# A change to a kernel

A Trainium2 kernel in raw Bass. Each change is traced through the code before it is run; then its result is given, and at the end why.

## The inputs

From the reference program:

~~~python
kernel_name = 'mk_gnn_resnorm_d2_gnn_r8_3cdf98'
~~~

The reference program's inputs, by name, type and shape:

~~~text
x: float32 [12500, 256]
src: int32 [200000]
dst: int32 [200000]
edge_type_64: int32 [200000]
L0_gnn_query_emb: float32 [256]
L0_gnn_Wq: float32 [256, 256]
L0_gnn_bq: float32 [256]
L0_gnn_Wk: float32 [256, 256]
L0_gnn_bk: float32 [256]
L0_gnn_Wv: float32 [256, 256]
L0_gnn_bv: float32 [256]
L0_gnn_rel_w: float32 [64, 64]
L0_gnn_Wo: float32 [256, 256]
L0_gnn_bo: float32 [256]
L0_gnn_gamma: float32 [256]
L0_gnn_beta: float32 [256]
L1_gnn_W1: float32 [256, 256]
L1_gnn_b1: float32 [256]
L1_gnn_W2: float32 [256, 256]
L1_gnn_b2: float32 [256]
L1_gnn_wa1: float32 [256]
L1_gnn_ba1: float32 [1]
L1_gnn_wa2: float32 [256]
L1_gnn_ba2: float32 [1]
~~~

## The kernel

This version passes the check below. Parts that the changes do not touch are left out, as marked.

~~~python
import concourse.bass as bass
from concourse import mybir
from contextlib import ExitStack
fp32 = mybir.dt.float32
bf16 = mybir.dt.bfloat16
i32 = mybir.dt.int32
u8 = mybir.dt.uint8
ALU = mybir.AluOpType
ACT = mybir.ActivationFunctionType
AX = mybir.AxisListType
P = 128
N = 12500
E = 200000
D = 256
H = 4
DH = D // H
R = 64
NB = -(-N // P)
LAST_ROWS = N - (NB - 1) * P
T = -(-E // P)
U = 4
V = 4
TURN = U * V
LAG = 2
RING = 32
LANDING = RING // U
TG = -(-T // U)
# ... lines 28 to 33 stand in the diff
X_RING = 6
DEEP = 10
G = -(-(T + NB - 1) // TURN) * V
QUARTER = G // 4
S = G * U
BANKS = -(-S // 512)
C = S // P
AW = D + H
XW = D + 4
LOGN = 18
FREE = 11
F = (1 << LOGN) // P
NODE_BITS = 14
NODE_MASK = (1 << NODE_BITS) - 1
KEY_BIAS = 1 << 30
# ... lines 49 to 63 stand in the diff
class Serial:
    def __init__(self, eng, sem, per_loop=0):
        self.eng, self.sem, self.per_loop, self.n, self.turn = eng, sem, per_loop, 0, 0
    def __call__(self, ins):
        self.n += 1
        ins.then_inc(self.sem, 1)
        self.eng.wait_ge(self.sem, self.turn + self.n)
    def enter(self, i, per_turn):
        self.turn, self.start, self.per = i * per_turn, self.n, per_turn
    def leave(self, turns):
        assert self.n - self.start == self.per, (self.n, self.start, self.per)
        self.n, self.turn = self.start + self.per * turns, 0
def block_pairs(eng, body):
    body(0, 0)
    body(1, 1)
    with eng.Fori(1, NB // 2 - 1) as i:
        body(2 * i, 0)
# ... lines 81 to 91 left out
def skewed(eng, stages, step=None):
    deepest = max(lag for lag, _ in stages)
    first = -(-(deepest + 4) // 4) * 4
    last = first + (NB - 1 - first) // 4 * 4
    def turn(i, w):
# ... lines 97 to 99 left out
    for i in range(first):
        turn(i, i % 4)
    with eng.Fori(first // 4, last // 4) as i:
        if step:
            step.enter(i - first // 4, step.per_loop)
        for w in range(4):
            turn(4 * i + w, w)
        if step:
            step.leave(last // 4 - first // 4)
    for i in range(last, NB + deepest):
        turn(i, i % 4)
def rows_of(b):
    return LAST_ROWS if isinstance(b, int) and b == NB - 1 else P
def blocks_of(nc, eng, places, g):
    at = (g % QUARTER) * U
    return nc.values_load_multi_w_load_instructions(
        places[g // QUARTER * 32:g // QUARTER * 32 + 1, at:at + U], engines=[eng.engine], min_val=0, max_val=NB - 1,
        skip_runtime_bounds_check_because="the merged order of tiles and blocks ends at the last block")[1]
def slots_of(nc, eng, slots, g):
    at = (g % QUARTER) * U
    return nc.values_load_multi_w_load_instructions(
        slots[g // QUARTER * 32:g // QUARTER * 32 + 1, at:at + U], engines=[eng.engine], min_val=0, max_val=RING - 1,
        skip_runtime_bounds_check_because="the numbers were cut to the ring's size")[1]
def gnn_kernel(nc, x, src, dst, edge_type, query, wq, bq, wk, bk, wv, bv, rel_w, wo, bo, gamma, beta,
               w1, b1, w2, b2, wa1, ba1, wa2, ba2, out):
    with ExitStack() as ctx:
        def sb(name, shape, dt=fp32):
            return ctx.enter_context(nc.sbuf_tensor(name, shape, dt))
# ... lines 128 to 130 left out
        t["kv_rows"] = dram("kv_rows", (N, 2 * D))
        t["v_edges"] = dram("v_edges", (S * P, D))
        t["xj_rows"] = dram("xj_rows", (N, XW))
        t["what_rows"] = dram("what_rows", (G, 2, IDS, P), u8)
        t["local0_in"] = dram("local0_in", (P, S))
        t["a1_rows"] = dram("a1_rows", (S, P))
        t["sorted_keys"] = dram("sorted_keys", (1 << LOGN,), i32)
        t["node_tab"] = sb("node_tab", [P, NB * AW])
        t["ident"] = sb("ident", [P, P])
        t["ident_h"] = sb("ident_h", [P, P], bf16)
        t["iota"] = sb("iota", [P, P])
        t["ones"] = sb("ones", [P, P])
# ... lines 143 to 145 left out
        with ExitStack() as layer0:
            t["other0"] = layer0.enter_context(nc.sbuf_tensor("other0", [P, S], i32))
            t["places0"] = layer0.enter_context(nc.sbuf_tensor("places0", [P, S // 4], i32))
            t["score"] = layer0.enter_context(nc.sbuf_tensor("score", [P, S * H], fp32))
            t["keys"] = [layer0.enter_context(nc.sbuf_tensor(f"keys{u}", [P, F], i32)) for u in range(2)]
            t["two_signs"] = layer0.enter_context(nc.sbuf_tensor("two_signs", [P, 8], fp32))
            t["local0"] = t["keys"][0][:, 0:S].bitcast(fp32)
# ... lines 153 to 157 left out
        t["other1"] = sb("other1", [P, S], i32)
        t["local1"] = sb("local1", [P, S])
        t["places1"] = sb("places1", [P, S // 4], i32)
        t["block_hot"] = sb("block_hot", [P, S])
        t["step_id"], t["tile_base"] = sb("step_id", [P, S // 4], i32), sb("tile_base", [P, C])
# ... lines 163 to 169 left out
def project(nc, t, query, wq, bq, wk, bk, wv, bv):
    x, tab, ident, ones = t["x"], t["node_tab"], t["ident"], t["ones"]
    with ExitStack() as ctx:
        def sb(name, shape, dt=fp32):
            return ctx.enter_context(nc.sbuf_tensor(name, shape, dt))
        def pb(name, shape):
            return [ctx.enter_context(nc.psum_tensor(f"{name}{u}", shape, fp32)) for u in range(2)]
        def sem(name):
            t["spent"].append(ctx.enter_context(nc.semaphore(name)))
            return t["spent"][-1]
# ... lines 180 to 187 left out
        ps_xt, ps_q, ps_kv = pb("ps_xt", [P, 2, P]), pb("ps_node_q", [P, D]), pb("ps_node_kv", [P, 2 * D])
# ... lines 189 to 193 left out
        full_p = E // F
        even_p = full_p // 32 * 32
        rest = E - full_p * F
        block = ctx.enter_context(nc.Block())
        @block.sync
        def _(sp):
# ... lines 200 to 209 left out
            for n, a in enumerate((bq, bk, bv)):
                sp.dma_start(b_wide[:, n * D:(n + 1) * D], a.partition_broadcast(P)).then_inc(biases_in, 16)
            sp.wait_ge(pads_set, 1)
            for n, a in enumerate((t["src"], t["dst"])):
                sp.dma_start(keys[n][0:even_p, :], a[0:even_p * F].rearrange("(p f) -> p f", f=F)).then_inc(keys_in, 16)
                sp.dma_start(keys[n][even_p:full_p, :], a[even_p * F:full_p * F].rearrange("(p f) -> p f", f=F)).then_inc(keys_in, 16)
                sp.dma_start(keys[n][full_p:full_p + 1, 0:rest],
                             a[full_p * F:E].rearrange("(p f) -> p f", p=1)).then_inc(keys_in, 16)
# ... lines 218 to 227 left out
        def _(pool):
            step = Serial(pool, pool_step)
            for m, base in ((t["ident"], 0.0), (t["ident_h"], 0.0)):
# ... lines 231 to 234 left out
            step(nc.gpsimd.memset(keys[0][96:P, :], PAD_NODE))
            nc.gpsimd.memset(keys[1][96:P, :], 0).then_inc(pads_set, 1)
            pool.wait_ge(pads_set, 1)
            step(nc.gpsimd.memset(ones[:, :], 1.0))
# ... lines 239 to 245 left out
        def _(act):
# ... lines 247 to 249 left out
            for b in range(NB):
# ... lines 251 to 253 left out
                for c in range(2):
                    last = nc.scalar.activation(enh[b % 2][:, c, :], ps_xt[b % 2][:, c, :], ACT.Identity, bias=q01[:, c:c + 1])
                last.then_inc(enh_ready, 1)
                if b == 0:
                    act.wait_ge(biases_in, 3 * 16)
                    nc.scalar.mul(b_wide[:, 0:D], b_wide[:, 0:D], float(DH) ** -0.5).then_inc(bias_ready, 1)
        @block.tensor
        def _(pe):
            def transpose(b):
                pe.wait_ge(x_loaded[b % 4], 16 * (b // 4 + 1))
                if b >= 2:
                    pe.wait_ge(enh_ready, b - 1)
                for c in range(2):
                    last = nc.tensor.transpose(ps_xt[b % 2][:, c, :], x_in[b % 4][:, c * P:(c + 1) * P], ident[:, :])
                last.then_inc(xt_ready, 1)
# ... lines 269 to 271 left out
            for b in range(NB):
# ... lines 273 to 282 left out
                for c in range(2):
                    last = nc.tensor.matmul(ps_q[b % 2][:, :], enh[b % 2][:, c, :], w_qkv[:, c, 0:D], start=(c == 0), stop=(c == 1))
                last.then_inc(q_done, 1)
        @block.vector
        def _(dve):
            pair = [keys[0][:, :].bitcast(fp32), keys[1][:, :].bitcast(fp32)]
            def sort():
# ... lines 290 to 292 left out
                dve.tensor_scalar(keys[0][:, :], keys[0][:, :], NODE_BITS, KEY_BIAS, ALU.logical_shift_left, ALU.bitwise_or).then_inc(key_step, 1)
# ... lines 294 to 305 left out
                for k in range(1, FREE + 1):
# ... lines 307 to 314 left out
                    dve.tensor_scalar(v, v, -1.0, None, ALU.mult).then_inc(key_step, 1)
                    done += 1
                    yield
                    if k == FREE:
                        dve.wait_ge(key_step, done)
                        dve.tensor_scalar(z, z, sign[:, 0:1], None, ALU.mult).then_inc(key_step, 1)
                        done += 1
                        yield
                    for j in range(k - 1, -1, -1):
                        a, b = (v.rearrange("p (n two d) -> p n two d", two=2, d=1 << j) for v in (pair[now], pair[1 - now]))
                        dve.wait_ge(key_step, done)
                        dve.tensor_tensor(b[:, :, 0, :], a[:, :, 0, :], a[:, :, 1, :], ALU.min)
                        yield
# ... lines 328 to 330 left out
                        yield
                assert now == MERGES[0][1]
# ... lines 333 to 336 left out
            for b in range(NB):
# ... lines 338 to 340 left out
                dve.tensor_tensor(kv_out[b % 4][:, :], ps_kv[b % 2][:, :], b_wide[:, D:3 * D], ALU.add).then_inc(kv_ready, 1)
# ... lines 342 to 344 left out
                dve.scalar_tensor_tensor(tab[:, b * AW:b * AW + D], ps_q[b % 2][:, :], float(DH) ** -0.5, b_wide[:, 0:D],
                                         ALU.mult, ALU.add).then_inc(q_kept, 1)
# ... lines 347 to 351 left out
def build_steps(nc, t, layer):
    with ExitStack() as ctx:
        def sb(name, shape, dt=fp32):
            return ctx.enter_context(nc.sbuf_tensor(f"{name}_{layer}", shape, dt))
        def sem(name):
            t["spent"].append(ctx.enter_context(nc.semaphore(f"{name}_{layer}")))
            return t["spent"][-1]
        names = (("dst", "src", "edge_type"), ("key",))[layer]
        other, places = t[f"other{layer}"], t[f"places{layer}"]
        local = t["local1"] if layer else sb("local_made", [P, S])
        raw = {n: t["score"][:, k * S:(k + 1) * S].bitcast(i32).rearrange("q (c e) -> q c e", e=P) for k, n in enumerate(names)}
        node = sb("sorted_src", [P, C, P], i32) if layer else raw["dst"]
        arrays = [node, raw["key"]] if layer else [node, raw["src"], raw["edge_type"]]
# ... lines 365 to 369 left out
        before = sb("before", [P, C, 2, P], bf16)
        hit = sb("hit", [P, C, 2, P])
        what = None if layer else sb("what", [P, 2, S], bf16)
        turned_what = None if layer else sb("turned_what", [P, 2, C, P], u8)
# ... lines 374 to 385 left out
        full_c = T // P
# ... lines 387 to 391 left out
        def _(sp):
            if layer:
                sp.dma_start(raw["key"][:, :, :], t["sorted_keys"][0:C * P * P].rearrange("(c q e) -> q c e", q=P, e=P))\
# ... lines 395 to 409 left out
            for half in range(2):
                for k in range(U):
                    sp.dma_start(by_chunk[:, :, half, k, :], turned_what[k::U, 0, :, :]).then_inc(stored, 16)
            sp.wait_ge(what_copied, 2)
            for half in range(2):
                for j in range(PAIRS):
                    sp.dma_start(by_chunk[:, :, half, U + j, :], turned_what[2 * j + half::U, 1, :, :]).then_inc(stored, 16)
            sp.wait_ge(stored, (1 + 2 * IDS) * 16)
        @block.gpsimd
        def _(pool):
            step = Serial(pool, pool_step)
            if layer == 0:
                for n, pad in zip(names, (PAD_NODE, 0, 0)):
# ... lines 423 to 432 left out
            if layer:
                step(nc.gpsimd.iota(t["step_id"][:, :], [[1, S // 4]], base=0, channel_multiplier=S // 4 // 32))
# ... lines 435 to 437 left out
        def _(act):
            if layer == 0:
                act.wait_ge(edges_in, loads * 16)
                for a in arrays[1:]:
                    nc.scalar.copy(a[:, :, :].bitcast(fp32), a[:, :, :]).then_inc(far_ready, 1)
            for n, (v, chunks) in enumerate(fills):
                if v > 0:
                    into = what[:, 1, :] if v == 2 else other
                    act.wait_ge(val_ready, n + 1)
                    nc.scalar.copy(into[:, chunks[0] * P:(chunks[-1] + 1) * P].rearrange("p (c s) -> p c s", s=P),
# ... lines 448 to 450 left out
            if layer == 0:
                act.wait_ge(what_turned, 1)
                nc.scalar.activation(turned_what[:, 0, :, :], ps_what[:, 0, 0:C, :], ACT.Copy, bias=1.0).then_inc(what_copied, 1)
                act.wait_ge(what_turned, 2)
                act.wait_ge(odd_set, 1)
                nc.scalar.activation(turned_what[:, 1, :, :], ps_what[:, 1, 0:C, :], ACT.Identity, bias=odd[:, 0:1]).then_inc(what_copied, 1)
        @block.vector
        def _(dve):
# ... lines 459 to 461 left out
            if layer:
                step(dve.tensor_scalar(node[:, :, :], raw["key"][:, :, :], NODE_BITS, NODE_MASK,
                                       ALU.logical_shift_right, ALU.bitwise_and))
            step(dve.tensor_scalar(last_block[:, :], node[:, :, P - 1], 7, None, ALU.logical_shift_right))
            step(dve.tensor_scalar(tile_end[:, :, 1], last_block[:, :], partition[:, 0:1], None, ALU.add))
            step(dve.tensor_scalar(tile_end[:, 1:C, 0], tile_end[:, 0:C - 1, 1], -float(P), None, ALU.add))
            dve.tensor_tensor(before.rearrange("q c k s -> q (c k) s"), t["iota"][:, :].unsqueeze(1).broadcast_to([P, 2 * C, P]),
                              tile_end[:, :, :].rearrange("q c k -> q (c k)").unsqueeze(2).broadcast_to([P, 2 * C, P]), ALU.is_gt)\
                .then_inc(before_ready, 1)
            step(dve.tensor_copy(node[:, :, :].bitcast(fp32), node[:, :, :]))
            if layer:
                step(dve.tensor_scalar(raw["key"][:, :, :], raw["key"][:, :, :], NODE_MASK, None, ALU.bitwise_and))
                step(dve.tensor_copy(raw["key"][:, :, :].bitcast(fp32), raw["key"][:, :, :]))
# ... lines 475 to 478 left out
            step(dve.tensor_tensor(block_row[:, :, :], iota_p[:, :].unsqueeze(1).broadcast_to([P, C, P]), ps_tile[:, 0:C, :],
# ... lines 480 to 484 left out
            for quarter in range(4):
                step(dve.tensor_copy(places[32 * quarter:32 * quarter + 1, :],
                                     row[32 * quarter:32 * quarter + 1, quarter * S // 4:(quarter + 1) * S // 4]))
            for n, (v, chunks) in enumerate(fills):
                if v == 0:
                    dve.wait_ge(val_ready, n + 1)
                    dve.scalar_tensor_tensor(local[:, chunks[0] * P:(chunks[-1] + 1) * P].rearrange("p (c s) -> p c s", s=P),
                                             block_row[:, chunks[0]:chunks[-1] + 1, :], -float(P),
                                             ps_val[n % BANKS][:, 0:len(chunks), :], ALU.mult, ALU.add).then_inc(val_left[n % BANKS], 1)
            for k in range(BANKS):
                dve.wait_ge(val_left[k], len(range(k, len(fills), BANKS)))
            if layer == 0:
# ... lines 497 to 500 left out
                dve.tensor_scalar(odd[:, :], odd_bits[:, :], float(R), 1.0, ALU.mult, ALU.add).then_inc(odd_set, 1)
        @block.tensor
        def _(pe):
# ... lines 504 to 513 left out
            for n, (v, chunks) in enumerate(fills):
                if n >= BANKS:
                    pe.wait_ge(val_left[n % BANKS], n // BANKS)
                for c in chunks:
                    if layer and v:
                        last = nc.tensor.transpose(ps_val[n % BANKS][:, c - chunks[0], :], arrays[v][:, c, :].bitcast(fp32), t["ident"][:, :])
                        continue
                    near = [c - 1, c] if c else [c]
                    for a in near:
                        last = nc.tensor.matmul(ps_val[n % BANKS][:, c - chunks[0], :], arrays[v][:, a, :].bitcast(fp32),
                                                hit[:, c, a - c + 1, :], start=(a == near[0]), stop=(a == c))
                last.then_inc(val_ready, 1)
            if layer == 0:
                pe.wait_ge(tile_left, 1)
                pe.wait_ge(nodes_set, 1)
                for n in range(2):
                    for c in range(C):
                        last = nc.tensor.transpose(ps_what[:, n, c, :], what[:, n, c * P:(c + 1) * P], t["ident_h"][:, :])
                    last.then_inc(what_turned, 1)
def edge_scores(nc, t, rel_w):
    with ExitStack() as ctx:
        def sb(name, shape, dt=fp32):
            return ctx.enter_context(nc.sbuf_tensor(name, shape, dt))
        def pb(name, shape, dt=fp32):
            return ctx.enter_context(nc.psum_tensor(name, shape, dt))
# ... lines 539 to 561 stand in the diff
        @block.sync
        def _(sp):
            sp.wait_ge(rel_zeroed, 1)
            for half in range(2):
                sp.dma_start(rel_in[half * R:(half + 1) * R, half, :], rel_w).then_inc(weights_in, 16)
            def spread(g):
                if g >= SPREAD:
                    sp.wait_ge(apart_ready, g - SPREAD + 1)
                sp.dma_start(spreads[g % SPREAD][:, :, :].rearrange("p n e -> p (n e)"),
                             t["what_rows"][g, :, :, :].rearrange("h n e -> h (n e)").unsqueeze(1).broadcast_to([2, R, IDS * P]))\
                    .then_inc(spread_in[g % SPREAD], 16)
            for g in range(SPREAD - 1):
                spread(g)
            for g in range(G):
                if g + SPREAD - 1 < G:
                    spread(g + SPREAD - 1)
                if g == MERGED_AT + 4:
                    sp.wait_ge(merged, 1)
                    sp.dma_start(t["sorted_keys"].rearrange("(p f) -> p f", f=F), keys[MERGED_IN][:, :]).then_inc(keys_out, 16)
# ... lines 581 to 586 left out
            for u in range(KV_RING):
                sp.wait_ge(v_stored[u], 16 * len(range(u, G, KV_RING)))
            sp.wait_ge(local_in, 16)
        @block.gpsimd
        def _(pool):
            nc.gpsimd.memset(rel_in[:, :, :], 0.0).then_inc(rel_zeroed, 1)
            nc.gpsimd.iota(minus_p[:, :], [[1, 1]], base=-1, channel_multiplier=-1,
                           allow_small_or_imprecise_dtypes=True).then_inc(minus_ready, 1)
            for g in range(G):
                if g >= KV_RING:
                    pool.wait_ge(scored, g - KV_RING + 1)
                    pool.wait_ge(v_stored[g % KV_RING], 16 * (g // KV_RING))
                for k in range(U):
                    pool.indirect_dma_start(out=rows[g % KV_RING][:, k, :], out_offset=None, in_=t["kv_rows"],
                                            in_offset=bass.IndirectOffsetOnAxis(ap=t["other0"][:, g * U + k:g * U + k + 1], axis=0))\
                        .then_inc(rows_in[g % KV_RING], 16)
        @block.scalar
        def _(act):
# ... lines 605 to 625 stand in the diff
                return (z[:, first:end].rearrange("p (n two d) -> p n two d", two=2, d=distance) for z in (pair[now], pair[1 - now]))
            def merge():
                flips, done, now = 0, 0, MERGES[0][1]
                for k in range(FREE + 1, LOGN + 1):
                    for q in range(4):
                        v = pair[now][:, q * F // 4:(q + 1) * F // 4]
                        if done:
# ... lines 633 to 646 stand in the diff
                            dve.tensor_tensor(b[:, :, 0, :], a[:, :, 0, :], a[:, :, 1, :], ALU.min)
                            if parts == 1:
                                yield
                            last = dve.tensor_tensor(b[:, :, 1, :], a[:, :, 0, :], a[:, :, 1, :], ALU.max)
                            if j == 0:
                                last.then_inc(to_flip, 1)
                            elif q == parts - 1:
                                last.then_inc(exchanged, 1)
                            yield
                        if j:
# ... lines 657 to 665 stand in the diff
                            dve.wait_ge(exchanged, done)
                        a, b = halves(now, 1 << j, 0, F)
                        dve.tensor_tensor(b[:, :, 0, :], a[:, :, 0, :], a[:, :, 1, :], ALU.min)
                        yield
                        dve.tensor_tensor(b[:, :, 1, :], a[:, :, 0, :], a[:, :, 1, :], ALU.max).then_inc(exchanged, 1)
                        done += 1
                        now = 1 - now
                        yield
                assert now == MERGED_IN
                dve.wait_ge(exchanged, done)
                dve.sem_inc(merged, 1)
                yield
            merging = merge()
# ... lines 679 to 690 stand in the diff
                if 1 <= g <= MERGED_AT:
                    next(merging)
            dve.wait_ge(scored, G)
        @block.tensor
        def _(pe):
            pe.wait_ge(rel_ready, 1)
            for g in range(G):
# ... lines 698 to 720 stand in the diff
        def sb(name, shape, dt=fp32):
            return ctx.enter_context(nc.sbuf_tensor(name, shape, dt))
        def sem(name):
            t["spent"].append(ctx.enter_context(nc.semaphore(name)))
            return t["spent"][-1]
        W = S * H
        tab = t["node_tab"]
        y, fwd, bwd = tab[:, 0:W], tab[:, W:2 * W], tab[:, 2 * W:3 * W]
        loc, valid, pen = (tab[:, 3 * W + k * S:3 * W + (k + 1) * S] for k in range(3))
        score = t["score"]
        def by_edge(v):
            return v.rearrange("q (c e) -> q c e", e=P)
        def by_head(v):
            return v.rearrange("q (c h e) -> q c h e", h=H, e=P)
        def all_heads(v):
            return by_edge(v).unsqueeze(2).broadcast_to([P, C, H, P])
        restart = sb("restart", [P, W + 1])
        differs = by_edge(fwd[:, 0:S])
        ends = sb("ends", [P, 4, C, H])
        rows = [score[0:H, k * S:(k + 1) * S] for k in range(2)] + [sb(f"node_row{k}", [H, S])[:, :] for k in range(2)]
        cont, cont_pen = sb("cont", [H, S + 1]), rows[2]
        reach = [sb("reach", [H, S])[:, :], rows[3]]
        carry = [v[0:H, :] for v in (valid, pen)]
        ps_y = [ctx.enter_context(nc.psum_tensor(f"ps_y{u}", [P, H, P], fp32)) for u in range(2)]
        ps_rows = ctx.enter_context(nc.psum_tensor("ps_rows", [P, 4 * 512], fp32))
        ps_carry = ctx.enter_context(nc.psum_tensor("ps_carry", [P, 2, C, H], fp32))
# ... lines 747 to 755 left out
        def _(pe):
            ident = t["ident"]
            for c in range(C):
                last = nc.tensor.transpose(ps_rows[:, c * P:(c + 1) * P], t["local0"][:, c * P:(c + 1) * P], ident[:, :])
            last.then_inc(loc_turned, 1)
            for c in range(C):
                if c >= 2:
                    pe.wait_ge(y_copied, c - 1)
                s = score[:, c * P * H:(c + 1) * P * H].rearrange("p (s h) -> p h s", h=H)
                for h in range(H):
                    last = nc.tensor.transpose(ps_y[c % 2][:, h, :], s[:, h, :], ident[:, :])
# ... lines 767 to 769 left out
            for k in (2, 3):
                if k > 2:
                    pe.wait_ge(nodes_copied, k - 2)
                for c in range(C):
                    last = nc.tensor.transpose(ps_rows[0:H, c * P:(c + 1) * P], ends[:, k, c, :], ident[:, :])
# ... lines 775 to 777 left out
            for k in range(2):
                if k:
                    pe.wait_ge(ends_copied, k)
                for c in range(C):
                    last = nc.tensor.transpose(ps_rows[0:H, c * P:(c + 1) * P], ends[:, k, c, :], ident[:, :])
                last.then_inc(ends_turned, 1)
            pe.wait_ge(carry_ready, 1)
            for k in range(2):
                for c in range(C):
                    last = nc.tensor.transpose(ps_carry[:, k, c, :], carry[k][:, c * P:(c + 1) * P], ident[0:H, 0:H])
            last.then_inc(carry_turned, 1)
            for c in range(C):
# ... lines 790 to 792 left out
                for h in range(H):
                    last = nc.tensor.transpose(ps_y[c % 2][:, h, :], by_head(y)[:, c, h, :], ident[:, :])
                last.then_inc(w_turned, 1)
        @block.gpsimd
        def _(pool):
            for c in range(C):
                cols = slice(c * P * H, (c + 1) * P * H)
# ... lines 800 to 805 left out
        def _(act):
            act.wait_ge(loc_turned, 1)
            nc.scalar.copy(loc, ps_rows[:, 0:S]).then_inc(loc_copied, 1)
            act.wait_ge(differs_ready, 1)
            nc.scalar.activation(by_head(restart[:, 0:W])[:, :, :, 1:P], differs[:, :, 1:P].unsqueeze(2).broadcast_to([P, C, H, P - 1]),
                                 ACT.Copy, scale=LOWEST).then_inc(restart_ready, 1)
            for k in range(2):
                act.wait_ge(nodes_turned, k + 1)
                nc.scalar.copy(rows[2 + k], ps_rows[0:H, 0:S]).then_inc(nodes_copied, 1)
            act.wait_ge(reach_ready, 1)
            nc.scalar.activation(cont_pen, cont[:, 0:S], ACT.Copy, scale=-LOWEST, bias=LOWEST).then_inc(pens_ready, 1)
            for k in range(2):
                act.wait_ge(reach_ready, 2 + k)
                nc.scalar.activation(reach[k], reach[k], ACT.Copy, scale=-LOWEST, bias=LOWEST).then_inc(pens_ready, 1)
            for k in range(2):
                act.wait_ge(ends_turned, k + 1)
                nc.scalar.copy(rows[k], ps_rows[0:H, 0:S]).then_inc(ends_copied, 1)
            for c in range(C):
                act.wait_ge(w_turned, c + 1)
                nc.scalar.activation(score[:, c * P * H:(c + 1) * P * H].rearrange("p (s h) -> p h s", h=H), ps_y[c % 2][:, :, :],
# ... lines 826 to 828 left out
        def _(dve):
# ... lines 830 to 834 left out
            step(dve.scalar_tensor_tensor(valid, loc, float(P - 1), valid, ALU.is_le, ALU.mult))
            step(dve.tensor_scalar(pen, valid, 1.0, -LOWEST, ALU.subtract, ALU.mult))
            for c in range(C):
                dve.wait_ge(y_turned, c + 1)
                dve.tensor_tensor(by_head(y)[:, c, :, :], ps_y[c % 2][:, :, :], by_edge(pen)[:, c:c + 1, :].broadcast_to([P, H, P]), ALU.add)\
                    .then_inc(y_copied, 1)
            dve.memset(by_head(restart[:, 0:W])[:, :, :, 0], LOWEST)
            step(dve.memset(restart[:, W:W + 1], LOWEST))
            for k, edge, none in ((2, P - 1, 2.0), (3, 0, 1.0)):
                shape = [P, C, H]
                at = by_edge(loc)[:, :, edge:edge + 1].broadcast_to(shape)
                step(dve.tensor_scalar(ends[:, k, :, :], at, none, None, ALU.add))
                step(dve.tensor_tensor(ends[:, k, :, :], ends[:, k, :, :], by_edge(valid)[:, :, edge:edge + 1].broadcast_to(shape), ALU.mult))
# ... lines 848 to 852 left out
            dve.memset(cont[:, S:S + 1], 0.0)
            step(dve.tensor_tensor_scan(fwd, restart[:, 0:W], y, LOWEST, ALU.add, ALU.max))
            step(dve.tensor_copy(ends[:, 0, :, :], by_head(fwd)[:, :, :, P - 1]))
            dve.wait_ge(nodes_copied, 2)
            leave_end, leave_start, last_node, first_node = rows
            step(dve.tensor_tensor(cont[:, 1:S], first_node[:, 1:S], last_node[:, 0:S - 1], ALU.is_equal))
            step(dve.tensor_tensor(first_node[:, :], first_node[:, :], last_node[:, :], ALU.is_equal))
            dve.sem_inc(reach_ready, 1)
            step(dve.tensor_tensor(reach[0], first_node, cont[:, 0:S], ALU.mult))
            dve.sem_inc(reach_ready, 1)
            dve.tensor_tensor(reach[1], first_node, cont[:, 1:S + 1], ALU.mult).then_inc(reach_ready, 1)
            step(dve.tensor_tensor_scan(bwd[:, ::-1], restart[:, W:0:-1], y[:, ::-1], LOWEST, ALU.add, ALU.max))
            step(dve.tensor_copy(ends[:, 1, :, :], by_head(bwd)[:, :, :, 0]))
# ... lines 866 to 868 left out
            step(dve.memset(carry[1][:, S - 1:S], LOWEST))
            dve.wait_ge(ends_copied, 1)
            step(dve.tensor_tensor_scan(leave_end[:, :], reach[0], leave_end[:, :], LOWEST, ALU.add, ALU.max))
            step(dve.tensor_tensor(carry[0][:, 1:S], leave_end[:, 0:S - 1], cont_pen[:, 1:S], ALU.add))
            dve.wait_ge(ends_copied, 2)
            step(dve.tensor_tensor_scan(leave_start[:, ::-1], reach[1][:, ::-1], leave_start[:, ::-1], LOWEST, ALU.add, ALU.max))
            step(dve.tensor_tensor(carry[1][:, 0:S - 1], leave_start[:, 1:S], cont_pen[:, 1:S], ALU.add))
            dve.sem_inc(carry_ready, 1)
            dve.wait_ge(carry_turned, 1)
            for k, edge in ((0, 0), (1, P - 1)):
                step(dve.tensor_copy(ends[:, k, :, :], by_head(y)[:, :, :, edge]))
                step(dve.tensor_tensor(by_head(y)[:, :, :, edge], by_head(y)[:, :, :, edge], ps_carry[:, k, :, :], ALU.max))
            step(dve.tensor_tensor_scan(fwd, restart[:, 0:W], y, LOWEST, ALU.add, ALU.max))
            step(dve.tensor_tensor_scan(bwd[:, ::-1], restart[:, W:0:-1], y[:, ::-1], LOWEST, ALU.add, ALU.max))
            for k, edge in ((0, 0), (1, P - 1)):
                step(dve.tensor_copy(by_head(y)[:, :, :, edge], ends[:, k, :, :]))
            for c in range(C + 1):
                if c < C:
                    cols = slice(c * P * H, (c + 1) * P * H)
                    dve.tensor_tensor(fwd[:, cols], fwd[:, cols], bwd[:, cols], ALU.max).then_inc(maxed, 1)
                if c:
                    cols = slice((c - 1) * P * H, c * P * H)
                    dve.wait_ge(maxed, c)
                    dve.tensor_tensor(y[:, cols], y[:, cols], fwd[:, cols], ALU.subtract).then_inc(less_max, 1)
            for c in range(C):
                dve.wait_ge(w_turned, c + 1)
                dve.memset(y[:, c * P * H:(c + 1) * P * H], 0.0).then_inc(emptied, 1)
            dve.wait_ge(emptied, C)
def aggregate(nc, t):
    with ExitStack() as ctx:
        def sb(name, shape, dt=fp32):
            return ctx.enter_context(nc.sbuf_tensor(name, shape, dt))
        def sem(name):
            return ctx.enter_context(nc.semaphore(name))
        tab = t["node_tab"]
        hot = [sb(f"a_hot{u}", [P, U, P]) for u in range(4)]
# ... lines 905 to 908 left out
        far_ready, hot_ready, summed, added = sem("a_far_ready"), sem("a_hot_ready"), sem("a_summed"), sem("a_added")
# ... lines 910 to 915 left out
        def _(sp):
            for g in range(G):
# ... lines 918 to 922 left out
        def _(pool):
            for spent in t["spent"]:
                pool.sem_clear(spent)
            for g in range(G):
                pool.wait_ge(rows_in[g % DEEP], 16 * (g // DEEP + 1))
                weight = t["score"][:, g * U * H:(g + 1) * U * H].rearrange("p (k h) -> p k h", h=H)
                by_head = terms[g % DEEP][:, :, 0:D].rearrange("p k (h d) -> p k h d", h=H)
                nc.gpsimd.tensor_tensor(by_head, by_head, weight.unsqueeze(3).broadcast_to([P, U, H, DH]), ALU.mult).then_inc(weighed, 1)
        @block.scalar
        def _(act):
            def measure(g):
                if g >= 3:
                    act.wait_ge(hot_ready, g - 2)
                for k in range(by_act(g)):
                    at = g * U + k
                    last = nc.scalar.activation(far[g % 3][:, k, :], t["iota"][:, :], ACT.Abs, scale=-1.0, bias=t["local0"][:, at:at + 1])
                last.then_inc(far_ready, 1)
            def put_weights(g):
                if g >= DEEP:
                    act.wait_ge(summed, g - DEEP + 1)
                nc.scalar.copy(terms[g % DEEP][:, :, D:AW],
                               t["score"][:, g * U * H:(g + 1) * U * H].rearrange("p (k h) -> p k h", h=H)).then_inc(weights_put, 1)
            def encode(g):
# ... lines 946 to 948 left out
                nc.scalar.activation(hot[g % 4][:, 0:by_act(g), :], far[g % 3][:, 0:by_act(g), :], ACT.Relu, scale=-1.0, bias=t["ones"][:, 0:1]).then_inc(hot_ready, 1)
# ... lines 950 to 956 left out
        def _(dve):
# ... lines 958 to 962 left out
            def encode_last(g):
                at = g * U + U - 1
                if g >= 4:
                    dve.wait_ge(summed, g - 3)
                dve.tensor_scalar(hot[g % 4][:, U - 1, :], ps_iota, t["local0"][:, at:at + 1], None, ALU.is_equal).then_inc(last_hot, 1)
# ... lines 968 to 972 left out
            for g in range(G):
                for k, acc in enumerate(sums):
# ... lines 975 to 978 left out
                    dve.tensor_tensor(acc, acc, ps_sum[g % 2][:, k, 0:AW], ALU.add).then_inc(added, 1)
# ... lines 980 to 984 left out
            dve.wait_ge(added, G * U)
        @block.tensor
        def _(pe):
            for g in range(G):
                pe.wait_ge(hot_ready, g + 1)
# ... lines 990 to 999 left out
def update_nodes(nc, t, wo, bo, gamma, beta, w1, b1, w2, b2, wa1, ba1, wa2, ba2):
    with ExitStack() as ctx:
        def sb(name, shape, dt=fp32):
            return ctx.enter_context(nc.sbuf_tensor(name, shape, dt))
        def ring(name, shape, n=4):
            return [sb(f"{name}{u}", shape) for u in range(n)]
        def pb(name, shape):
            return [ctx.enter_context(nc.psum_tensor(f"{name}{u}", shape, fp32)) for u in range(2)]
        def sem(name):
            return ctx.enter_context(nc.semaphore(name))
        tab, ident, ones_h = t["node_tab"], t["ident"], t["ones_h"]
# ... lines 1011 to 1073 left out
        def _(pool):
# ... lines 1075 to 1083 left out
            for b in range(NB):
# ... lines 1085 to 1087 left out
                nc.gpsimd.tensor_tensor(z[b % 4], y[b % 4], wide["gamma"][:, :], ALU.mult).then_inc(z_scaled, 1)
                pool.wait_ge(z_scaled, b + 1)
                nc.gpsimd.tensor_tensor(z[b % 4], z[b % 4], wide["beta"][:, :], ALU.add).then_inc(z_moved, 1)
                pool.wait_ge(z_moved, b + 1)
                nc.gpsimd.tensor_tensor(z[b % 4], z[b % 4], x_in[b % X_RING][:, :], ALU.add).then_inc(z_ready, 1)
        @block.scalar
        def _(act):
            act.wait_ge(pads_set, 5)
            def fifth(b):
# ... lines 1097 to 1100 left out
                nc.scalar.activation(hx[b % 4][:, 0:2 * D], ps_h[b % 2][:, :], ACT.Copy, scale=0.2).then_inc(fifth_ready, 1)
            def copy_x1_t(b):
# ... lines 1103 to 1105 left out
                nc.scalar.copy(x1_t[b % 4][:, :, :], ps_x1[b % 2][:, :, :]).then_inc(x1_t_ready, 1)
            def root_z(b):
                act.wait_ge(z_var, b + 1)
                nc.scalar.activation(small[b % 8][:, 18:19], small[b % 8][:, 15:16], ACT.Sqrt, bias=eps[:, 0:1]).then_inc(z_std, 1)
            def double(b):
                act.wait_ge(x1_ready, b + 1)
                nc.scalar.activation(tab[:, b * AW:b * AW + D], x1[b % 4], ACT.Copy, scale=2.0).then_inc(doubled, 1)
            def root_y(b):
                act.wait_ge(y_var, b + 1)
                nc.scalar.activation(small[b % 8][:, 16:17], small[b % 8][:, 13:14], ACT.Sqrt, bias=eps[:, 0:1]).then_inc(y_std, 1)
            def copy_msg_t(b):
# ... lines 1117 to 1119 left out
                nc.scalar.copy(msg_t[b % 4][:, :, :], ps_msg[b % 2][:, :, :]).then_inc(msg_t_ready, 1)
# ... lines 1121 to 1176 left out
        def _(dve):
            den = slots[:, :, D:AW]
            dve.tensor_scalar(alone[:, :].unsqueeze(2), den[:, :, 0:1], 0.0, None, ALU.is_equal).then_inc(over_ready, 1)
# ... lines 1180 to 1194 left out
            def add_x(b):
# ... lines 1196 to 1199 left out
                dve.tensor_tensor(y[b % 4], ps_o[b % 2][:, :], x_in[b % X_RING][:, :], ALU.add).then_inc(y_ready, 1)
# ... lines 1201 to 1203 left out
            def divide(b):
                if b >= 4:
                    dve.wait_ge(msg_turned, b - 3)
                dve.tensor_tensor(msg[b % 4].rearrange("p (h d) -> p h d", h=H), tab[:, b * AW:b * AW + D].rearrange("p (h d) -> p h d", h=H),
                                  over[:, b, :].unsqueeze(2).broadcast_to([P, H, DH]), ALU.mult).then_inc(divided, 1)
# ... lines 1209 to 1236 left out
            def fill_alone(b):
                dve.wait_ge(divided, b + 1)
                dve.wait_ge(v_loaded[b % 4], 16 * (b // 4 + 1))
                dve.scalar_tensor_tensor(msg[b % 4], v_in[b % 4][:, :], alone[:, b:b + 1], msg[b % 4], ALU.mult, ALU.add).then_inc(msg_ready, 1)
# ... lines 1241 to 1248 left out
def attend(nc, t):
    with ExitStack() as ctx:
        def sb(name, shape, dt=fp32):
            return ctx.enter_context(nc.sbuf_tensor(name, shape, dt))
        def sem(name):
            return ctx.enter_context(nc.semaphore(name))
# ... lines 1255 to 1286 left out
        def _(pool):
            for j in range(TG):
                if j >= LANDING:
                    pool.wait_ge(freed, j - LANDING + 1)
                for tile in range(j * U, (j + 1) * U):
                    at = tile % RING * XW
# ... lines 1293 to 1296 left out
        def _(act):
            act.wait_ge(a1_turned, 1)
            nc.scalar.copy(a1_stage[:, :], ps_a1).then_inc(a1_staged, 1)
            for n, (lo, hi) in enumerate(halves):
                act.wait_ge(a1_spread, n + 1)
                nc.scalar.copy(a1_steps[:, lo:hi, :], ps_steps[n][:, 0:hi - lo, :]).then_inc(a1_copied, 1)
# ... lines 1303 to 1312 left out
            for g in range(G):
                if g + LEAD < G:
                    load_a1(g + LEAD)
                at = g % QUARTER
# ... lines 1317 to 1322 left out
                for k in range(U):
                    last = nc.scalar.activation(att[g % ATT_RING][:, k, :], att[g % ATT_RING][:, k, :], ACT.Sigmoid,
                                                bias=a2[k])
                last.then_inc(att_ready, 1)
        @block.vector
        def _(dve):
# ... lines 1329 to 1331 left out
            dve.tensor_scalar(needs[:, :], needs[:, :], TG - 1, 1, ALU.min, ALU.add).then_inc(needs_set, 1)
            dve.tensor_scalar(slots[:, :], slots[:, :], RING - 1, None, ALU.bitwise_and).then_inc(slots_set, 1)
            step(dve.tensor_tensor(ends_at[:, :], t["tile_end1"][:, :, 1], t["tile_base"][:, :], ALU.add))
            dve.tensor_tensor(ends_diag[:, :, :], t["ident"][:, U - 1::U].unsqueeze(1).broadcast_to([P, C, P // U]),
                              ends_at[:, :].unsqueeze(2).broadcast_to([P, C, P // U]), ALU.mult).then_inc(ends_spread, 1)
# ... lines 1337 to 1349 left out
            def add(g, k, acc):
# ... lines 1351 to 1354 left out
                dve.tensor_tensor(acc, acc, ps_sum[g % 4][:, k, :], ALU.add).then_inc(added, 1)
# ... lines 1356 to 1363 left out
            dve.wait_ge(added, G * U)
        @block.tensor
        def _(pe):
            nc.tensor.transpose(ps_a1, t["a1_tab"][:, :], t["ident"][:, :]).then_inc(a1_turned, 1)
# ... lines 1368 to 1373 left out
            nc.tensor.matmul(ps_ends, t["ones"][:, 0:1], ends_diag[:, :, :], start=True, stop=True).then_inc(ends_summed, 1)
# ... lines 1375 to 1387 left out
def finish(nc, t):
    with ExitStack() as ctx:
        def sem(name):
            return ctx.enter_context(nc.semaphore(name))
# ... lines 1392 to 1409 left out
        def _(act):
            act.wait_ge(eps_set, 1)
            def root(b):
                act.wait_ge(var_ready, b + 1)
                nc.scalar.activation(small[b % 8][:, 8:9], small[b % 8][:, 7:8], ACT.Sqrt, bias=eps[:, 0:1]).then_inc(std_ready, 1)
# ... lines 1415 to 1426 left out
        def _(dve):
# ... lines 1428 to 1433 left out
            def normalise(b):
# ... lines 1435 to 1437 left out
                dve.tensor_scalar(y[b % 8][:, :], tab[:, b * AW:b * AW + D], small[b % 8][:, 6:7], small[b % 8][:, 9:10],
                                  ALU.subtract, ALU.mult).then_inc(normed, 1)
# ... lines 1440 to 1464 left out
~~~

## The check

Each version is built for the chip and then run in the instruction-level simulator with its race detector on. The run must end, and the outputs must be finite and agree with the reference within bounds. A version can fail by a data race, a semaphore race, a deadlock, NaN or inf, wrong values, a read of memory that it has not written, or a refusal by the build. The simulator fills memory that was never written with NaN and refuses most reads of bytes that still belong to an earlier tile.

## Change 1, to the kernel above

~~~diff
--- before.py
+++ after.py
@@ -28,6 +28,11 @@
 LEAD = 5
 ATT_RING = 8
 KV_RING = 5
+PICKS = 3
+HOTS = 3
+REL_LAG = 1
+PIECES = 8
+PIECE = 256
 SPREAD = 4
 PAIRS = U // 2
 IDS = U + PAIRS
@@ -49,15 +54,15 @@
 PAD_NODE = NB * P - 1
 EPS = 1e-5
 LOWEST = -1.0e30
-assert S % P == 0 and C * P >= T and PAD_NODE >= N and PAD_NODE < (1 << NODE_BITS) and NB <= P
+assert PIECE == U * DH and PIECE * PIECES == F and S % P == 0 and C * P >= T and PAD_NODE >= N and PAD_NODE < (1 << NODE_BITS) and NB <= P
 def plan_merges():
     plan, turn, now = [], 1, sum(range(1, FREE + 1)) % 2
     for k in range(FREE + 1, LOGN + 1):
         plan.append((turn, now))
         between = k - FREE
-        turn += 6 + 4 + (2 * (between - 2) + 4 if between > 1 else 0)
+        turn += PIECES + 4 + (2 * (between - 2) + 4 if between > 1 else 0)
         plan.append((turn - 4, between % 2))
-        turn += 4 + 2 * FREE
+        turn += PIECES - 1 + 2 * FREE
         now = FREE % 2
     return plan, turn, now
 MERGES, MERGED_AT, MERGED_IN = plan_merges()
@@ -539,23 +544,26 @@
         def sem(name):
             t["spent"].append(ctx.enter_context(nc.semaphore(name)))
             return t["spent"][-1]
-        rel_in = sb("rel_in", [2 * R, 2, DH])
         rel_02 = sb("rel_02", [2 * R, 2, DH])
         rows = [sb(f"s_rows{u}", [P, U, 2 * D]) for u in range(KV_RING)]
         minus_p = sb("minus_p", [P, 1])
         spreads = [sb(f"spread{u}", [P, IDS, P], u8) for u in range(SPREAD)]
-        apart = sb("apart", [P, IDS, P], bf16)
-        hot = [sb(f"hot{u}", [P, IDS, P]) for u in range(2)]
-        ps_q = [pb(f"ps_q{u}", [P, U, D]) for u in range(2)]
-        ps_rel = [pb(f"ps_rel{u}", [P, U, DH]) for u in range(2)]
+        apart = sb("apart", [P, IDS, P], u8)
+        hot = [sb(f"hot{u}", [P, IDS, P]) for u in range(HOTS)]
+        rel_in = hot[HOTS - 1][:, 0, :].rearrange("p (two d) -> p two d", two=2)
+        rel = [sb(f"rel{u}", [P, U, DH]) for u in range(2)]
+        ps_q = [pb(f"ps_q{u}", [P, U, D]) for u in range(PICKS)]
+        ps_small = [pb(f"ps_small{u}", [P, 2, U * DH]) for u in range(2)]
+        ps_rel = [half[:, 0, :].rearrange("p (k d) -> p k d", d=DH) for half in ps_small]
+        ps_flip = [half[:, 1, :] for half in ps_small]
         weights_in, rel_ready, rel_zeroed = sem("rel_in_sem"), sem("rel_ready"), sem("rel_zeroed")
         rows_in, rows_used = [nc.alloc_semaphore(name=f"s_rows_in{u}") for u in range(KV_RING)], sem("s_rows_used")
         minus_ready, apart_ready, hot_ready = (sem(f"s_{n}") for n in ("minus_ready", "apart_ready", "hot_ready"))
         v_stored, spread_in = [sem(f"s_v_stored{u}") for u in range(KV_RING)], [sem(f"s_spread_in{u}") for u in range(SPREAD)]
         picked, picked_used, scored = sem("s_picked"), sem("s_picked_used"), sem("s_scored")
+        rel_picked, rel_copied = sem("s_rel_picked"), sem("s_rel_copied")
         keys, two_signs, ident = t["keys"], t["two_signs"], t["ident"]
         pair = [keys[0][:, :].bitcast(fp32), keys[1][:, :].bitcast(fp32)]
-        ps_flip = pb("ps_flip", [P, 2, 512])
         to_flip, flipped, flip_copied = sem("to_flip"), sem("flipped"), sem("flip_copied")
         exchanged, merged, keys_out, local_in = sem("exchanged"), sem("merged"), sem("keys_out"), sem("local_in")
         block = ctx.enter_context(nc.Block())
@@ -605,21 +613,28 @@
             act.wait_ge(weights_in, 2 * 16)
             nc.scalar.mul(rel_02[:, :, :], rel_in[:, :, :], 0.2).then_inc(rel_ready, 1)
             act.wait_ge(minus_ready, 1)
-            for g in range(G):
-                act.wait_ge(spread_in[g % SPREAD], 16 * (g // SPREAD + 1))
-                if g:
-                    act.wait_ge(hot_ready, g)
-                nc.scalar.activation(apart[:, :, :], spreads[g % SPREAD][:, :, :], ACT.Abs, bias=minus_p[:, 0:1]).then_inc(apart_ready, 1)
-                act.wait_ge(apart_ready, g + 1)
-                if g >= 2:
-                    act.wait_ge(picked, g - 1)
-                nc.scalar.activation(hot[g % 2][:, :, :], apart[:, :, :], ACT.Relu,
-                                     scale=-1.0, bias=t["ones"][:, 0:1]).then_inc(hot_ready, 1)
-                for f, (at, _) in enumerate(MERGES):
-                    q = g - at - 4
-                    if 0 <= q < 4:
-                        act.wait_ge(flipped, 4 * f + q + 1)
-                        nc.scalar.copy(pair[0][:, q * 512:(q + 1) * 512], ps_flip[:, q % 2, :]).then_inc(flip_copied, 1)
+            for g in range(G + REL_LAG):
+                if g < G:
+                    act.wait_ge(spread_in[g % SPREAD], 16 * (g // SPREAD + 1))
+                    if g:
+                        act.wait_ge(hot_ready, g)
+                    nc.scalar.activation(apart[:, :, :], spreads[g % SPREAD][:, :, :], ACT.Abs, bias=minus_p[:, 0:1]).then_inc(apart_ready, 1)
+                    act.wait_ge(apart_ready, g + 1)
+                    if g >= HOTS:
+                        act.wait_ge(picked_used, g - HOTS + 1)
+                    nc.scalar.activation(hot[g % HOTS][:, :, :], apart[:, :, :], ACT.Relu,
+                                         scale=-1.0, bias=t["ones"][:, 0:1]).then_inc(hot_ready, 1)
+                r = g - REL_LAG
+                if r >= 0:
+                    for f, (at, _) in enumerate(MERGES):
+                        n = r - at - 3
+                        if 0 <= n < PIECES:
+                            act.wait_ge(flipped, PIECES * f + n + 1)
+                            nc.scalar.copy(pair[0][:, n * PIECE:(n + 1) * PIECE], ps_flip[r % 2]).then_inc(flip_copied, 1)
+                    act.wait_ge(rel_picked, r + 1)
+                    if r >= 2:
+                        act.wait_ge(rows_used, r - 1)
+                    nc.scalar.copy(rel[r % 2][:, :, :], ps_rel[r % 2]).then_inc(rel_copied, 1)
         @block.vector
         def _(dve):
             def halves(now, distance, first, end):
@@ -633,14 +648,14 @@
                             dve.wait_ge(exchanged, done)
                         dve.tensor_scalar(v, v, two_signs[:, k - FREE - 1:k - FREE], None, ALU.mult).then_inc(to_flip, 1)
                         yield
-                    yield
-                    yield
+                    for _ in range(PIECES - 4):
+                        yield
                     now = 0
                     for j in range(k - FREE - 1, -1, -1):
                         parts = 4 if j in (0, k - FREE - 1) else 1
                         for q in range(parts):
                             if j == k - FREE - 1:
-                                dve.wait_ge(flip_copied, 4 * flips + q + 1)
+                                dve.wait_ge(flip_copied, PIECES * flips + PIECES // 4 * (q + 1))
                             else:
                                 dve.wait_ge(exchanged, done)
                             a, b = halves(now, 1 << j, q * F // parts, (q + 1) * F // parts)
@@ -657,9 +672,9 @@
                             done += 1
                         now = 1 - now
                     flips += 2
-                    for _ in range(4):
+                    for _ in range(PIECES - 1):
                         yield
-                    dve.wait_ge(flip_copied, 4 * flips)
+                    dve.wait_ge(flip_copied, PIECES * flips)
                     now = 0
                     for j in range(FREE - 1, -1, -1):
                         if j < FREE - 1:
@@ -679,12 +694,13 @@
             for g in range(G):
                 key = rows[g % KV_RING][:, :, 0:D]
                 by_head = key.rearrange("p k (h d) -> p k h d", h=H)
-                dve.wait_ge(picked, g + 1)
+                dve.wait_ge(rel_copied, g + 1)
                 dve.wait_ge(rows_in[g % KV_RING], 16 * U * (g // KV_RING + 1))
-                dve.tensor_tensor(by_head, by_head, ps_rel[g % 2][:, :, :].unsqueeze(2).broadcast_to([P, U, H, DH]), ALU.add)\
+                dve.tensor_tensor(by_head, by_head, rel[g % 2][:, :, :].unsqueeze(2).broadcast_to([P, U, H, DH]), ALU.add)\
                     .then_inc(rows_used, 1)
                 dve.wait_ge(rows_used, g + 1)
-                dve.tensor_tensor(key, key, ps_q[g % 2][:, :, :], ALU.mult).then_inc(picked_used, 1)
+                dve.wait_ge(picked, g + 1)
+                dve.tensor_tensor(key, key, ps_q[g % PICKS][:, :, :], ALU.mult).then_inc(picked_used, 1)
                 dve.wait_ge(picked_used, g + 1)
                 dve.tensor_reduce(t["score"][:, g * U * H:(g + 1) * U * H].rearrange("p (k h) -> p k h", h=H), by_head, AX.X, ALU.add)\
                     .then_inc(scored, 1)
@@ -698,23 +714,29 @@
                 q = [t["node_tab"][:, bass.ds(block * AW, D)] for block in blocks_of(nc, pe, t["places0"], g)]
                 for rows_q in q:
                     pe.lower_ap(rows_q)
+                pe.wait_ge(hot_ready, g + 1)
                 if g >= 2:
-                    pe.wait_ge(picked_used, g - 1)
-                pe.wait_ge(hot_ready, g + 1)
+                    pe.wait_ge(rel_copied, g - 1)
+                for f, (at, _) in enumerate(MERGES):
+                    n = g - 2 - at - 3
+                    if 0 <= n < PIECES:
+                        pe.wait_ge(flip_copied, PIECES * f + n + 1)
                 for j in range(PAIRS):
-                    nc.tensor.matmul(ps_rel[g % 2][:, 2 * j:2 * j + 2, :], hot[g % 2][:, U + j, :], rel_02[:, :, :], start=True, stop=True)
+                    last = nc.tensor.matmul(ps_rel[g % 2][:, 2 * j:2 * j + 2, :], hot[g % HOTS][:, U + j, :], rel_02[:, :, :],
+                                            start=True, stop=True)
+                last.then_inc(rel_picked, 1)
+                if g >= PICKS:
+                    pe.wait_ge(picked_used, g - PICKS + 1)
                 for k in range(U):
-                    last = nc.tensor.matmul(ps_q[g % 2][:, k, :], hot[g % 2][:, k, :], q[k], start=True, stop=True)
+                    last = nc.tensor.matmul(ps_q[g % PICKS][:, k, :], hot[g % HOTS][:, k, :], q[k], start=True, stop=True)
                 last.then_inc(picked, 1)
                 for f, (at, source) in enumerate(MERGES):
-                    q = g - at - 2
-                    if 0 <= q < 4:
-                        pe.wait_ge(to_flip, 4 * f + q + 1)
-                        if 4 * f + q >= 2:
-                            pe.wait_ge(flip_copied, 4 * f + q - 1)
-                        for c in range(4):
-                            col = (4 * q + c) * P
-                            last = nc.tensor.transpose(ps_flip[:, q % 2, c * P:(c + 1) * P], pair[source][:, col:col + P], ident[:, :])
+                    n = g - at - 3
+                    if 0 <= n < PIECES:
+                        pe.wait_ge(to_flip, 4 * f + n // 2 + 1)
+                        for c in range(PIECE // P):
+                            col = n * PIECE + c * P
+                            last = nc.tensor.transpose(ps_flip[g % 2][:, c * P:(c + 1) * P], pair[source][:, col:col + P], ident[:, :])
                         last.then_inc(flipped, 1)
 def softmax_numerators(nc, t):
     with ExitStack() as ctx:
~~~

### Trace

1. Hunks in order.
 - Constants: PICKS=3, HOTS=3, REL_LAG=1, PIECES=8, PIECE=256.
 - Assert and `plan_merges`: new turn counts, feeding `MERGES` and `MERGED_AT`.
 - Buffers: `rel_in` becomes a view of `hot[2]`; `apart` becomes u8; `hot` has 3 slots; `rel` (2 slots, SBUF) is new; `ps_q` has 3 slots; `ps_rel` and `ps_flip` become halves of `ps_small`; semaphores `rel_picked` and `rel_copied` are new.
 - ScalarE: loop of G+1 trips, with flip copies and a `rel` copy at r=g-1.
 - `merge()`: padding yields and `flip_copied` thresholds.
 - VectorE scoring: reads `rel` from SBUF and `ps_q[g % 3]`.
 - TensorE: new waits, and flips of 256 columns at g=at+3+n.

2. Constants. U*DH = 4*64 = 256 = PIECE, and F = 262144/128 = 2048 = 8*256, so the assert holds. T=1563, NB=98, G = 104*4 = 416, S=1664, C=13.

3. PSUM. `ps_q` is 3 × 4*256*4 = 12288 B, six banks. `ps_small` is 2 × 2*256*4 = 4096 B, two banks. The sum is 16384 B, exactly eight banks. Each `ps_q` matmul writes 1 KiB and stays in one bank. No other PSUM tensor is printed as live in this phase.

4. SBUF. Growth: +3072 (`hot`), +2048 (`rel`), -768 (`apart`), -512 (`rel_in`) = +3840 B. Printed live tensors:
 - `node_tab` 98*260*4 = 101920; ident, ident_h, iota, ones 1792; `other0` 6656; `places0` 1664; `score` 26624; `keys` 16384; `two_signs` 32. Sum 155072.
 - Phase: `rel_02` 512, `rows` 40960, `minus_p` 4 (32 if padded), `spreads` 3072, `apart` 768, `hot` 9216, `rel` 2048. Sum 56580.
 The total is 211652 B against about 208 KiB, leaving about 1,200 B. Lines 143 to 145 are left out and hold at least `ones_h`, at most 512 B if it is an fp32 [P, P]. The printed part fits; the rest cannot be formed.

5. Turn arithmetic. For k=12, DVE negates quarters in turns 1 to 4, idles 5 to 8, and exchanges in 9 to 12. The plan gives turn = 1+8+4 = 13 and at = 9, which matches. Seven idle turns 13 to 19 follow, then 22 turns from 20 to 41; the plan gives 13+7+22 = 42. For between=2 the top stage takes 4 and the j=0 stage 4, matching 4+2*0+4. The total is 7*41 + 24 + 30 = 341, so MERGED_AT = 342. The store at g=346 is below G=416. The last generator step, turn 342, does `dve.sem_inc(merged, 1)`.

6. Do pieces match quarters? Quarter q is 512 columns, pieces 2q and 2q+1. TensorE waits `4 * f + n // 2 + 1`, the increment of the right quarter. DVE waits `PIECES * flips + PIECES // 4 * (q + 1)` = 2(q+1) pieces, again that quarter. In an odd f with source 1, ScalarE overwrites `pair[0]` piece n after `flipped`, which followed `to_flip` of part n//2; that increment is on the max, the last reader of that part. With source 0 the piece overwritten is the piece just transposed. Neither overlaps.

7. Flip windows and banks. f=0 has at=1, so g is 4 to 11; f=1 has at=9, so g is 12 to 19; f=2 starts at 45. No two f share a g, so one piece per turn uses `ps_flip[g % 2]`, and ScalarE reads with r=g, the same parity.

8. Can TensorE write a `ps_small` bank while ScalarE reads it? At g=12, TensorE first waits `rel_copied` ≥ 11 (r=10) and, through n = 12-2-1-3 = 6, `flip_copied` ≥ 7 (r=10). Both earlier reads of bank 0 are finished. Later in the same g, transposes write the bank after `rel_picked` has fired. Could ScalarE already be reading `ps_rel`? In window turns ScalarE executes `act.wait_ge(flipped, PIECES * f + n + 1)` before the `ps_rel` copy, so the transposes are complete. Outside windows there are no transposes. The shared bank is ordered by bank, not only by address.

9. Does sharing damage data? The Trainium skill's PSUM page says a first matmul clears written bits over the bank and leaves the data. No group here accumulates over two matmuls. The rel values survive the transposes, and flip values are copied before the next rel matmul on that bank. This closes.

10. `rel_in` alias. Pool zeroes it, SP waits `rel_zeroed` and loads, ScalarE waits 32 and multiplies into `rel_02`. `hot[2]` is first overwritten at g=2, after ScalarE's own wait `hot_ready` ≥ 2 and after `rel_picked` ≥ 1, which TensorE gave only past `rel_ready`. The read is finished. The view is [128, 2, 64], the same shape as before.

11. `hot` ring. At g=3 ScalarE waits `picked_used` ≥ 1. DVE's multiply of group 0 waited `picked` ≥ 1, on the last matmul of group 0. The page on TensorE says matmuls complete in program order, so the rel matmuls, issued earlier, are also done. For the last group g=415, slot 1, the wait is 413, group 412, same slot.

12. `rel` and `ps_q` rings. ScalarE at r waits `rows_used` ≥ r-1, the add of group r-2. DVE waits `rel_copied` ≥ g+1. TensorE waits `picked_used` ≥ g-2, the multiply of g-3, same `ps_q` slot. All match. The extra trip g=416 copies r=415, so DVE's wait for 416 is met.

13. u8 `apart`. The input is 0 to 255 and bias is -1-p, so the absolute value is at most 254 (or 128 for input 0). Every integer fits u8, and Relu(1-x) still gives 1 only for x=0. ScalarE already reads u8 here and writes u8 in `turned_what`. Rewriting `apart` waits `hot_ready` ≥ g.

14. Deadlock? TensorE at g needs `to_flip` from a DVE turn no later than g-3, or at+n//2; DVE turn g-3 needs `rel_copied` g-2 and `picked` g-2, both from earlier trips. ScalarE trip g=r+1 needs TensorE trip r and DVE's add r-2, behind merge turn r-3. A merge turn at+8+q waits for the piece of r = at+4+2q, which is no later for q ≤ 3: q=3, at=1 gives turn 12 and r=11. The full wait comes at turn 20 for f=1 (last piece r=19), copied in ScalarE trip 20. DVE scoring of 20 already needed `rel_copied` 21. No cycle.

15. Semaphores. `rel_picked` is incremented by TensorE only, `rel_copied` by ScalarE only, once per group, in order. Both go into `t["spent"]` through `sem`. The added DVE add reads two SBUF inputs, both from partition 0, so they start in one quadrant. The `rows_used` wait still separates add and multiply.

16. Weighing. No fault found. The riskiest access is the transpose into a bank that ScalarE also reads for `ps_rel`; it is closed by `act.wait_ge(flipped, ...)` before the copy and TensorE's two waits at the head of each trip. The remaining doubt is SBUF space, with about 1,200 B before the unseen tensors. The forecast is a pass.

Verdict before the run: it passes the check (chance of passing: 84 in 100).

### Result

The version passed the check. It also gave the right result on a Trainium2 chip.

## Why change 1 passed

A near version failed with a data race:

~~~text
PsumBankConflict: PSUM bank conflict (core 0): DVE READ(ps_small) and the earlier PE WRITE(ps_small) both use PSUM bank 6, partitions 0-31, and nothing orders them: the earlier instruction is PE instruction #705 and engine DVE is only synchronized with PE instructions through #703.
Prior Instruction I-16676 :  PE Matmult out=[dt.float32@ps_small_set+384:[[1024, 128], [1, 128]]] in=[dt.float32@rel_02_set:[[128, 128], [1, 128]], dt.float32@hot1_set+640:[[768, 128], [1, 128]]] start_tensor_calc=True stop_tensor_calc=True tile_size=(128, 128) tile_position=(0, 0) 
[cut]
~~~

From that version to this one (the hunks that bear on the fault; 5 others are left out):

~~~diff
--- before.py
+++ after.py
@@ -543,15 +545,16 @@
             t["spent"].append(ctx.enter_context(nc.semaphore(name)))
             return t["spent"][-1]
-        rel_in = sb("rel_in", [2 * R, 2, DH])
         rel_02 = sb("rel_02", [2 * R, 2, DH])
         rows = [sb(f"s_rows{u}", [P, U, 2 * D]) for u in range(KV_RING)]
         minus_p = sb("minus_p", [P, 1])
         spreads = [sb(f"spread{u}", [P, IDS, P], u8) for u in range(SPREAD)]
-        apart = sb("apart", [P, IDS, P], bf16)
-        hot = [sb(f"hot{u}", [P, IDS, P]) for u in range(PICKS)]
+        apart = sb("apart", [P, IDS, P], u8)
+        hot = [sb(f"hot{u}", [P, IDS, P]) for u in range(HOTS)]
+        rel_in = hot[HOTS - 1][:, 0, :].rearrange("p (two d) -> p two d", two=2)
+        rel = [sb(f"rel{u}", [P, U, DH]) for u in range(2)]
         ps_q = [pb(f"ps_q{u}", [P, U, D]) for u in range(PICKS)]
-        ps_small = pb("ps_small", [P, PICKS + 1, U, DH])
-        ps_rel = [ps_small[:, u, :, :] for u in range(PICKS)]
-        ps_flip = ps_small[:, PICKS, :, :].rearrange("p k d -> p (k d)")
+        ps_small = [pb(f"ps_small{u}", [P, 2, U * DH]) for u in range(2)]
+        ps_rel = [half[:, 0, :].rearrange("p (k d) -> p k d", d=DH) for half in ps_small]
+        ps_flip = [half[:, 1, :] for half in ps_small]
         weights_in, rel_ready, rel_zeroed = sem("rel_in_sem"), sem("rel_ready"), sem("rel_zeroed")
         rows_in, rows_used = [nc.alloc_semaphore(name=f"s_rows_in{u}") for u in range(KV_RING)], sem("s_rows_used")
@@ -610,19 +614,26 @@
             nc.scalar.mul(rel_02[:, :, :], rel_in[:, :, :], 0.2).then_inc(rel_ready, 1)
             act.wait_ge(minus_ready, 1)
-            for g in range(G):
-                act.wait_ge(spread_in[g % SPREAD], 16 * (g // SPREAD + 1))
-                if g:
-                    act.wait_ge(hot_ready, g)
-                nc.scalar.activation(apart[:, :, :], spreads[g % SPREAD][:, :, :], ACT.Abs, bias=minus_p[:, 0:1]).then_inc(apart_ready, 1)
-                act.wait_ge(apart_ready, g + 1)
-                if g >= PICKS:
-                    act.wait_ge(picked_used, g - PICKS + 1)
-                nc.scalar.activation(hot[g % PICKS][:, :, :], apart[:, :, :], ACT.Relu,
-                                     scale=-1.0, bias=t["ones"][:, 0:1]).then_inc(hot_ready, 1)
-                for f, (at, _) in enumerate(MERGES):
-                    n = g - at - 5
-                    if 0 <= n < PIECES:
-                        act.wait_ge(flipped, PIECES * f + n + 1)
-                        nc.scalar.copy(pair[0][:, n * PIECE:(n + 1) * PIECE], ps_flip[:, :]).then_inc(flip_copied, 1)
+            for g in range(G + REL_LAG):
+                if g < G:
+                    act.wait_ge(spread_in[g % SPREAD], 16 * (g // SPREAD + 1))
+                    if g:
+                        act.wait_ge(hot_ready, g)
+                    nc.scalar.activation(apart[:, :, :], spreads[g % SPREAD][:, :, :], ACT.Abs, bias=minus_p[:, 0:1]).then_inc(apart_ready, 1)
+                    act.wait_ge(apart_ready, g + 1)
+                    if g >= HOTS:
+                        act.wait_ge(picked_used, g - HOTS + 1)
+                    nc.scalar.activation(hot[g % HOTS][:, :, :], apart[:, :, :], ACT.Relu,
+                                         scale=-1.0, bias=t["ones"][:, 0:1]).then_inc(hot_ready, 1)
+                r = g - REL_LAG
+                if r >= 0:
+                    for f, (at, _) in enumerate(MERGES):
+                        n = r - at - 3
+                        if 0 <= n < PIECES:
+                            act.wait_ge(flipped, PIECES * f + n + 1)
+                            nc.scalar.copy(pair[0][:, n * PIECE:(n + 1) * PIECE], ps_flip[r % 2]).then_inc(flip_copied, 1)
+                    act.wait_ge(rel_picked, r + 1)
+                    if r >= 2:
+                        act.wait_ge(rows_used, r - 1)
+                    nc.scalar.copy(rel[r % 2][:, :, :], ps_rel[r % 2]).then_inc(rel_copied, 1)
         @block.vector
         def _(dve):
@@ -684,9 +695,10 @@
                 key = rows[g % KV_RING][:, :, 0:D]
                 by_head = key.rearrange("p k (h d) -> p k h d", h=H)
-                dve.wait_ge(picked, g + 1)
+                dve.wait_ge(rel_copied, g + 1)
                 dve.wait_ge(rows_in[g % KV_RING], 16 * U * (g // KV_RING + 1))
-                dve.tensor_tensor(by_head, by_head, ps_rel[g % PICKS][:, :, :].unsqueeze(2).broadcast_to([P, U, H, DH]), ALU.add)\
+                dve.tensor_tensor(by_head, by_head, rel[g % 2][:, :, :].unsqueeze(2).broadcast_to([P, U, H, DH]), ALU.add)\
                     .then_inc(rows_used, 1)
                 dve.wait_ge(rows_used, g + 1)
+                dve.wait_ge(picked, g + 1)
                 dve.tensor_tensor(key, key, ps_q[g % PICKS][:, :, :], ALU.mult).then_inc(picked_used, 1)
                 dve.wait_ge(picked_used, g + 1)
@@ -703,11 +715,19 @@
                 for rows_q in q:
                     pe.lower_ap(rows_q)
+                pe.wait_ge(hot_ready, g + 1)
+                if g >= 2:
+                    pe.wait_ge(rel_copied, g - 1)
+                for f, (at, _) in enumerate(MERGES):
+                    n = g - 2 - at - 3
+                    if 0 <= n < PIECES:
+                        pe.wait_ge(flip_copied, PIECES * f + n + 1)
+                for j in range(PAIRS):
+                    last = nc.tensor.matmul(ps_rel[g % 2][:, 2 * j:2 * j + 2, :], hot[g % HOTS][:, U + j, :], rel_02[:, :, :],
+                                            start=True, stop=True)
+                last.then_inc(rel_picked, 1)
                 if g >= PICKS:
                     pe.wait_ge(picked_used, g - PICKS + 1)
-                pe.wait_ge(hot_ready, g + 1)
-                for j in range(PAIRS):
-                    nc.tensor.matmul(ps_rel[g % PICKS][:, 2 * j:2 * j + 2, :], hot[g % PICKS][:, U + j, :], rel_02[:, :, :], start=True, stop=True)
                 for k in range(U):
-                    last = nc.tensor.matmul(ps_q[g % PICKS][:, k, :], hot[g % PICKS][:, k, :], q[k], start=True, stop=True)
+                    last = nc.tensor.matmul(ps_q[g % PICKS][:, k, :], hot[g % HOTS][:, k, :], q[k], start=True, stop=True)
                 last.then_inc(picked, 1)
                 for f, (at, source) in enumerate(MERGES):
@@ -715,9 +735,7 @@
                     if 0 <= n < PIECES:
                         pe.wait_ge(to_flip, 4 * f + n // 2 + 1)
-                        if f or n:
-                            pe.wait_ge(flip_copied, PIECES * f + n)
                         for c in range(PIECE // P):
                             col = n * PIECE + c * P
-                            last = nc.tensor.transpose(ps_flip[:, c * P:(c + 1) * P], pair[source][:, col:col + P], ident[:, :])
+                            last = nc.tensor.transpose(ps_flip[g % 2][:, c * P:(c + 1) * P], pair[source][:, col:col + P], ident[:, :])
                         last.then_inc(flipped, 1)
 def softmax_numerators(nc, t):
~~~

The rule, from the skill's PSUM page and the message: two engines must not touch one bank and quadrant together, even at different addresses.

The near version packed four 1 KiB slots into `ps_small`. Slots 0 and 1 shared a bank, as did slot 2 and the flip area. The printed write is at element 384, from `hot1_set+640`: slot 1, `j=1`. VectorE was reading the same bank, most likely slot 0 for the preceding group. The near version's rel matmuls wait on `picked_used` only for the group three back, and only from `g >= PICKS`, which protects the slot but not the neighbour being read.

Here each parity has its own bank, and VectorE reads the SBUF copy `rel[g % 2]`. The next `ps_rel` write uses the other bank. A return to the same bank waits on `rel_copied`, `g - 1`, and, where the trip two before it carried a flip, also on `flip_copied`, `PIECES * f + n + 1` with `n = g - 2 - at - 3`.

Sharing remains between `ps_rel` and `ps_flip` of one parity. There ScalarE executes `act.wait_ge(flipped, PIECES * f + n + 1)` and the flip copy before copying `ps_rel`, so the transposes have finished. Data survives because no group accumulates over several matmuls. This version also gave the right result on the chip.

The trace in hindsight. The forecast was right. Step 8 decided it: it ordered accesses by bank and found both TensorE waits and ScalarE's `flipped` wait before the `ps_rel` copy. Steps 3 and 9 supplied the bank count and the survival of the data. Step 4 rested partly on left-out lines: its printed total of 211652 B recounts, but "at least `ones_h`" was a guess. The build settles that the space fits, and the run settles the u8 `apart` of step 13 and the turn schedule of steps 5 and 14.

To carry over. When small PSUM tiles are packed together, map every slot to its bank and check that each writer waits for other engines' readers of the whole bank, or that they wait for it, not just where they share a slot. Moving a slow reader to an SBUF copy helps only if the copy's completion gates the next write to that bank and quadrant, or the copy waits for that write.
